# A change to a kernel

A Trainium2 kernel in raw Bass. Each change is traced through the code before it is run; then its result is given, and at the end why.

## The inputs

The reference program's inputs, by name, type and shape:

~~~text
x: float32 [1, 2048, 256]
ctx_768: float32 [1, 1601, 192]
L0_attn_Wr: float32 [1024, 256]
L0_attn_br: float32 [1024]
L0_attn_Wk: float32 [1024, 256]
L0_attn_bk: float32 [1024]
L0_attn_Wv: float32 [1024, 256]
L0_attn_bv: float32 [1024]
L0_attn_Wo: float32 [256, 1024]
L0_attn_bo: float32 [256]
L0_attn_time_decay: float32 [1024]
L0_attn_U: float32 [1024]
L0_xattn_ln1_g: float32 [256]
L0_xattn_ln1_b: float32 [256]
L0_xattn_ln2_g: float32 [192]
L0_xattn_ln2_b: float32 [192]
L0_xattn_Wq: float32 [256, 256]
L0_xattn_bq: float32 [256]
L0_xattn_Wk: float32 [192, 256]
L0_xattn_bk: float32 [256]
L0_xattn_Wv: float32 [192, 256]
L0_xattn_bv: float32 [256]
L0_xattn_Wo: float32 [256, 256]
L0_xattn_bo: float32 [256]
L0_ffn_w1: float32 [1024, 256]
L0_ffn_conv_w: float32 [1024, 1, 3]
L0_ffn_conv_b: float32 [1024]
L0_ffn_w2: float32 [256, 1024]
~~~

## The kernel

This version passes the check below. Parts that the changes do not touch are left out, as marked.

~~~python
import math
from contextlib import ExitStack
import concourse.bass as bass
from concourse import mybir
F32 = mybir.dt.float32
F16 = mybir.dt.float16
ALU = mybir.AluOpType
ACT = mybir.ActivationFunctionType
AX_X = mybir.AxisListType.X
P = 128
T, C, HC = 2048, 256, 1024
TK, D2, E = 1601, 192, 256
CH = 512
NCH = T // CH
TPC = CH // P
NT = T // P
KC = C // P
CT = HC // P
NU = NCH * CT
KT = -(-TK // P)
KTAIL = TK - (KT - 1) * P
NX = NCH * KT
DB = D2 - P
KEY_CHUNKS = [(k, min(CH, TK - k)) for k in range(0, TK, CH)]
XS = 16.0
WS = 64.0
PS = XS * WS
# ... lines 28 to 30 left out
_EPS = math.exp(-1 / 12)
EPS_RKV = (_EPS / 2.0, _EPS + 0.3 * 1 / 11, _EPS)
EXP_LO, EXP_HI = math.exp(-20.0), math.exp(10.0)
LN_SEED = 4
def bank_uses():
    last = len(KEY_CHUNKS) - 1
    def query(j):
# ... lines 38 to 49 stand in the diff
                plan.setdefault((j * KT + 9 + h, 0), []).append(("xqT", j - 1, h))
    plan.setdefault((KT + 10, 0), []).append(("wmean", 0, 0))
    plan[(NX + 1, 0)] = [("xqT", NCH - 1, h) for h in range(2)]
    n, table, used = 0, {}, {bank: 0 for bank in range(2, 6)}
    for spot in sorted(plan):
        table[spot] = []
        for use in plan[spot]:
# ... lines 57 to 61 left out
USES = bank_uses()
# ... lines 63 to 65 left out
def decoder_layer(nc, a, out):
    with ExitStack() as ctx:
        def sb(name, shape, dt=F32):
            return ctx.enter_context(nc.sbuf_tensor(name, shape, dt))
        xres = sb("xres", [P, NT, C])
# ... lines 71 to 73 left out
        cvec = sb("cvec", [P, C])
# ... lines 75 to 86 left out
        ffs = sb("ffs", [P, 12])
# ... lines 88 to 90 left out
        at = [0]
        def take(n, dt=F32):
            words = n if dt == F32 else n // 2
            v = reg[:, at[0]:at[0] + words]
            at[0] += words
            assert at[0] <= REG, at[0]
            return v if dt == F32 else v.bitcast(dt)
# ... lines 98 to 105 stand in the diff
        decw = take(HC, F16)
        ramp = take(T, F16)
        scratch0 = at[0]
# ... lines 109 to 117 left out
        at[0] = scratch0
# ... lines 119 to 130 left out
        v32 = take(2 * C).rearrange("p (k n) -> p k n", k=2)
        vrow = take(2 * C).rearrange("p (k n) -> p k n", k=2)
        vbias = take(C)
# ... lines 134 to 155 stand in the diff
        wrnd = take(KC * HC)
        assert at[0] <= XB
        at[0] = 0
        h2 = take(CT * T).rearrange("p (c n) -> p c n", c=CT)
        n16 = take(CT * T, F16).rearrange("p (c n) -> p c n", c=CT)
        habs = n16.rearrange("p c n -> p (c n)").bitcast(F32)[:, 0:2 * T].rearrange("p (b n) -> p b n", b=2)
        xqT = take(2 * KC * T, F16).rearrange("p (h k n) -> p h k n", h=2, k=KC)
# ... lines 163 to 168 left out
        xq32 = reg[:, xq0:xq0 + TPC * C].rearrange("p (t n) -> p t n", t=TPC)
        xqh = reg[:, xq0 + TPC * C:xq0 + 2 * TPC * C].bitcast(F16).rearrange("p (h t n) -> p h t n", h=2, t=TPC)
        ps = ctx.enter_context(nc.psum_tensor("ps", [P, 8, CH], F32))
        def ps16(bank):
            return ps[:, bank, :].bitcast(F16)
        def flat(bank, n=4):
            return ps[:, bank:bank + n, :].rearrange("p b n -> p (b n)")
        BR, BK, BV, BU, NBR, BKU, BVP = (cols[:, CT * i:CT * (i + 1)] for i in range(7))
        G1, B1, G2, B2, BQ, BKX, BVX, KB, QB, QKB, G1S, G2S = (xcols[:, 2 * i:2 * i + 2] for i in range(12))
        CB = xcols[:, 24:25]
# ... lines 179 to 182 left out
        S = Sems()
# ... lines 184 to 197 left out
        def used(eng, what, use):
            bank, n = WHERE[use]
            eng.wait_ge(S[f"bank{bank}_{what}"], n + 1)
        block = ctx.enter_context(nc.Block())
        @block.sync
        def _(eng):
# ... lines 204 to 223 left out
            eng.wait_ge(S["r_ps"], NU)
# ... lines 225 to 231 left out
        def _(eng):
            eng.memset(xtc[:, 0, :, 0:1], 0.0).then_inc(S["xt_zero"], 1)
            eng.memset(ctx32[:, KT - 1, :], 0.0).then_inc(S["ctx_zero"], 1)
            eng.memset(td32, 0.0).then_inc(S["td_zero"], 1)
            eng.memset(decw, 0.0).then_inc(S["td_zero"], 1)
# ... lines 237 to 245 left out
            eng.memset(kblk[:, :, 3, DB:P], 0.0).then_inc(S["ctx_zero"], 1)
            eng.wait_ge(S["ctx_zero"], 2)
            eng.memset(kblk[:, :, 3, DB:DB + 2], XS).then_inc(S["ctx_zero"], 1)
            for h, v in ((0, XS), (1, 0.0)):
                eng.memset(vals[:, h, :, C:C + 1], v).then_inc(S["ctx_zero"], 1)
            def interpolate_low(j, i):
# ... lines 252 to 257 stand in the diff
                    eng.memset(xtc[:, (NCH - 1) % 2, :, CH + 1:CH + 2], 0.0).then_inc(S["xt_zero"], 1)
                if u % CT == 1 and u < NU:
                    j = u // CT
                    eng.wait_ge(S["d_x"], 16 * NCH)
                    eng.wait_ge(S["d_rows"], 16 * 3)
                    for t in range(TPC * j, TPC * (j + 1)):
                        eng.tensor_tensor(xres[:, t], xres[:, t], bo_row[:, :], ALU.add).then_inc(S["x_plus_bo"], 1)
                if u < NU:
                    c, s = u % CT, u % NS
                    eng.wait_ge(S["cume_out"], u + 1)
                    eng.tensor_tensor(eu_b[:, s], cum_e[:, c, 0:CH], eu_b[:, s], ALU.add).then_inc(S["b_out"], 1)
                v = u - 2
                if 0 <= v < NU:
# ... lines 271 to 273 left out
                    eng.tensor_tensor(g16[1][:, v % 3], euv_a[:, v % NS], g16[0][:, v % 3], ALU.subtract).then_inc(S["glo"], 1)
                if u < NU:
                    eng.wait_ge(S["cumev_out"], u + 1)
# ... lines 277 to 282 stand in the diff
                for c in range(CT - POOL_TILES, CT):
                    eng.tensor_tensor(h2[:, c, cs], h2[:, c, cs], sbc[:, cs], ALU.mult).then_inc(S["m_pool"], 1)
        @block.scalar
        def _(eng):
# ... lines 287 to 303 left out
            def seeds(which, n, var, done, count):
                eng.wait_ge(S[var], count + 1)
                eng.activation(lnw[:, which, 1, 0:n], lnw[:, which, 0, 0:n], ACT.Ln).then_inc(S[done], 1)
                eng.wait_ge(S[done], 2 * count + 1)
                eng.activation(lnw[:, which, 1, 0:n], lnw[:, which, 1, 0:n], ACT.Exp, scale=-0.5).then_inc(S[done], 1)
            eng.wait_ge(S["ramp_made"], 1)
            eng.activation(ramp, ramp32, ACT.Copy, scale=XS).then_inc(S["ramp_ready"], 1)
            seeds(0, KT, "ctx_var", "ctx_seed", 0)
            for i in range(3):
                eng.wait_ge(S["d_wrkv"], 48)
                eng.activation(wrkv[0][:, i], w32[:, i], ACT.Copy, scale=WS).then_inc(S["w_hi"], 1)
            eng.wait_ge(S["d_wo"], 16)
            eng.activation(wo[0], wo32, ACT.Copy, scale=WS).then_inc(S["w_hi"], 1)
            eng.wait_ge(S["xw_scaled"], 2)
            eng.activation(qkw[:, 0], m232, ACT.Copy).then_inc(S["xw_hi"], 1)
            eng.activation(wvw[:, 0], v32, ACT.Copy).then_inc(S["xw_hi"], 1)
            for k in range(KT):
                eng.wait_ge(S["kt_ps"], k + 1)
                eng.activation(keysT[:, :, k * P:(k + 1) * P],
                               ps16(6 + k % 2)[:, 0:4 * P].rearrange("p (b n) -> p b n", b=4), ACT.Copy).then_inc(S["kt_ready"], 1)
            for k in range(KT):
                eng.wait_ge(S["v_sum"], k + 1)
                eng.activation(vals[:, 0, k, 0:C], vrow[:, k % 2], ACT.Copy).then_inc(S["v_hi"], 1)
            def interpolate(j, i):
# ... lines 328 to 332 left out
                eng.activation(xtmp, xtc[:, b, :, 2:CH + 2], ACT.Copy, scale=XS * (1.0 - EPS_RKV[i])).then_inc(S["xi_u"], 1)
            def interpolate_high(j, i):
                b, n = j % 2, 3 * j + i
                eng.wait_ge(S["xi_s"], n + 1)
                if j >= 2:
                    eng.wait_ge(S["r_ps"], CT * (j - 1))
                eng.activation(xi[0][:, b, i], xint[n % 2], ACT.Copy).then_inc(S["xi_hi"], 1)
            for i in range(3):
                interpolate(0, i)
# ... lines 342 to 349 stand in the diff
                    if u >= NS:
                        eng.wait_ge(S["d_done"], u - NS + 1)
                    eng.activation(eu_b[:, s], ps[:, bank], ACT.Exp, bias=BKU[:, c:c + 1], scale=1 / PS).then_inc(S["eu_out"], 1)
                v = u - 2
                if 0 <= v < NU:
# ... lines 355 to 358 left out
                    eng.activation(er_d[:, s2], er_d[:, s2], ACT.Exp, scale=-1.0).then_inc(S["r_out"], 1)
                if u < NU:
                    eng.wait_ge(S["kw_ps"], u + 1)
                    if u >= 2:
                        eng.wait_ge(S["cume_out"], u - 1)
                    eng.activation(e_sl[:, u % 2], ps[:, bank], ACT.Exp, bias=BK[:, c:c + 1], scale=1 / PS).then_inc(S["e_out"], 1)
                    eng.wait_ge(S["r_ps"], u + 1)
                    if u >= NS:
                        eng.wait_ge(S["g_out"], u - NS + 1)
                    eng.activation(er_d[:, s], ps[:, bank + 2], ACT.Exp, bias=NBR[:, c:c + 1], scale=-1 / PS).then_inc(S["er_out"], 1)
                if u >= CT and c == 5:
                    seeds(0, TPC, "y_var", "y_seed", u // CT - 1)
                if 0 <= v < NU:
# ... lines 372 to 374 left out
                    eng.activation(g16[0][:, v % 3], euv_a[:, v % NS], ACT.Copy).then_inc(S["ghi"], 1)
                if u < CT * (NCH - 1):
                    if 3 <= c < 6:
# ... lines 378 to 421 stand in the diff
                    s = n % 3
                    eng.wait_ge(S["s_ps"], n + 1)
                    if n >= 3:
                        eng.wait_ge(S["p_lo"], n - 2)
                    eng.activation(p32[:, s], ps[:, SCORE_BANK + n % 2], ACT.Exp, bias=ln64, scale=1 / PS).then_inc(S["p_out"], 1)
                    eng.wait_ge(S["p_out"], n + 1)
# ... lines 428 to 441 stand in the diff
                bank_step((n, 1))
            eng.wait_ge(S["w_tern"], 1)
            for c in range(CT + 1):
                if c < CT:
# ... lines 446 to 448 left out
                    eng.activation(cv[:, c % 2], flat(4 * (c % 2)), ACT.Identity, bias=ffc[:, c, 3:4],
                                   scale=ffc[:, c, 1:2]).then_inc(S["c_act"], 1)
# ... lines 451 to 457 left out
            for j in range(NCH):
                eng.wait_ge(S["sb_ps"], j + 1)
                eng.activation(sbc[:, j * CH:(j + 1) * CH], ps[:, 4 + j], ACT.Copy).then_inc(S["sb_out"], 1)
# ... lines 461 to 464 left out
        def _(eng):
            count = [0]
            def then(ins):
                count[0] += 1
                ins.then_inc(S["dve_step"], 1)
                eng.wait_ge(S["dve_step"], count[0])
            def ts(out, in0, s1, op0, s2=None, op1=None):
                if op1 is None:
                    return eng.tensor_scalar(out, in0, s1, None, op0)
                return eng.tensor_scalar(out, in0, s1, s2, op0, op1)
            def stt(out, in0, scalar, in1, op0, op1, **kw):
                return eng.scalar_tensor_tensor(out=out, in0=in0, scalar=scalar, in1=in1, op0=op0, op1=op1, **kw)
            def moments(which, tiles, var):
                n = len(tiles)
                for t, tile in enumerate(tiles):
                    last = eng.bn_stats(stats[:, which, t], tile)
                then(last)
                for t in range(n):
                    last = eng.bn_aggr(mv[:, which, t], stats[:, which, t])
                then(last)
                ts(lnw[:, which, 0, 0:n], mv[:, which, 0:n, 1], LN_EPS, ALU.add).then_inc(S[var], 1)
            def inv_sqrt(which, n, seed, count_, scale=1.0):
                w = lnw[:, which]
                eng.wait_ge(S[seed], 2 * count_ + 2)
                then(eng.tensor_tensor(w[:, 2, 0:n], w[:, 1, 0:n], w[:, 1, 0:n], ALU.mult))
                then(eng.tensor_tensor(w[:, 2, 0:n], w[:, 2, 0:n], w[:, 0, 0:n], ALU.mult))
                then(ts(w[:, 2, 0:n], w[:, 2, 0:n], -0.5 * scale, ALU.mult, 1.5 * scale, ALU.add))
                then(eng.tensor_tensor(w[:, 3, 0:n], w[:, 2, 0:n], w[:, 1, 0:n], ALU.mult))
            def normalise(out, in_, which, t):
                return ts(out, in_, mv[:, which, t, 0:1], ALU.subtract, lnw[:, which, 3, t:t + 1], ALU.mult)
# ... lines 495 to 508 left out
            eng.tensor_copy(tdp[:, 0:1], td32[:, 0:1]).then_inc(S["dec_ready"], 1)
# ... lines 510 to 558 left out
            stt(wo[1], wo32, WS, wo[0], ALU.mult, ALU.subtract).then_inc(S["w_ready"], 1)
            for k in range(KT):
# ... lines 561 to 563 left out
                stt(vrow[:, k % 2], ps[:, k % 4, 0:C], 1 / WS, vbias, ALU.mult, ALU.add).then_inc(S["v_sum"], 1)
                if k:
                    eng.wait_ge(S["v_hi"], k)
                    eng.tensor_tensor(vals[:, 1, k - 1, 0:C], vrow[:, (k - 1) % 2], vals[:, 0, k - 1, 0:C],
                                      ALU.subtract).then_inc(S["v_ready"], 1)
            eng.wait_ge(S["v_hi"], KT)
            eng.tensor_tensor(vals[:, 1, KT - 1, 0:C], vrow[:, (KT - 1) % 2], vals[:, 0, KT - 1, 0:C],
                              ALU.subtract).then_inc(S["v_ready"], 1)
            eng.wait_ge(S["v_ready"], KT)
            def interpolate(j, i):
                b, n = j % 2, 3 * j + i
                eng.wait_ge(S["xi_u"], n + 1)
                if n >= 2:
                    eng.wait_ge(S["xi_ready"], n - 1)
                stt(xint[n % 2], xtc[:, b, :, 0:CH], XS * EPS_RKV[i], xtmp, ALU.mult, ALU.add).then_inc(S["xi_s"], 1)
            for c_ in (cum_e, cum_ev):
                eng.memset(c_[:, :, 0:1], 0.0).then_inc(S["carry"], 1)
            for i in range(3):
                interpolate(0, i)
                eng.wait_ge(S["xi_hi"], i + 1)
                eng.tensor_tensor(xi[1][:, 0, i], xint[i % 2], xi[0][:, 0, i], ALU.subtract).then_inc(S["xi_ready"], 1)
            def y_out(j):
                eng.wait_ge(S["wo_ps"], CT * (j + 1))
                eng.wait_ge(S["x_plus_bo"], TPC * (j + 1))
                for h in range(2):
                    tiles = xres[:, TPC * j + 2 * h:TPC * j + 2 * h + 2].rearrange("p t n -> p (t n)")
                    stt(tiles, ps[:, 6 + h], 1 / PS, tiles, ALU.mult, ALU.add).then_inc(S["y_read"], 1)
            def y_moments(j):
                eng.wait_ge(S["y_read"], 2 * (j + 1))
                moments(0, [xres[:, TPC * j + t] for t in range(TPC)], "y_var")
            def x1_out(j):
                inv_sqrt(0, TPC, "y_seed", j)
                for t in range(TPC):
# ... lines 597 to 604 stand in the diff
                    s, vb = u % NS, 3 * (u % 2) + 1
                    eng.wait_ge(S["eu_out"], u + 1)
                    ts(eu_b[:, s], eu_b[:, s], EXP_HI, ALU.min, EXP_LO, ALU.max).then_inc(S["eu_clip"], 1)
                    eng.wait_ge(S["v_mm"], u + 1)
# ... lines 609 to 611 left out
                    stt(euv_a[:, s], ps[:, vb], BVP[:, c:c + 1], eu_b[:, s], ALU.add, ALU.mult).then_inc(S["euv_out"], 1)
                v = u - 1
                if 0 <= v < NU:
                    s = v % NS
                    eng.wait_ge(S["er_out"], v + 1)
                    eng.wait_ge(S["b_out"], v + 1)
                    stt(er_d[:, s], er_d[:, s], 1.0, eu_b[:, s], ALU.add, ALU.mult).then_inc(S["d_done"], 1)
                v = u - 2
                if 0 <= v < NU:
# ... lines 621 to 623 left out
                    stt(euv_a[:, s], euv_a[:, s], XS / PS, er_d[:, s], ALU.mult, ALU.mult).then_inc(S["g_out"], 1)
                if u < CT * (NCH - 1) and 3 <= c < 6:
                    interpolate(j + 1, c - 3)
                if u >= CT and u < NU and c == 4:
# ... lines 628 to 633 stand in the diff
                    eng.wait_ge(S["e_clip"], u + 1)
                    if u >= 2:
                        eng.wait_ge(S["cumev_out"], u - 1)
                    stt(ev_sl[:, u % 2], ps[:, vb], BVP[:, c:c + 1], e_sl[:, u % 2], ALU.add, ALU.mult).then_inc(S["ev_out"], 1)
# ... lines 638 to 644 left out
                    eng.tensor_tensor_scan(cum_e[:, c, 1:CH + 1], e_sl[:, u % 2], e_sl[:, u % 2], cum_e[:, c, 0:1],
                                           ALU.add, ALU.bypass).then_inc(S["cume_out"], 1)
# ... lines 647 to 697 stand in the diff
                then(ts(qsc[:, 0, 0:TPC], qsc[:, 0, 0:TPC], 1e-5, ALU.max))
                eng.reciprocal(qsc[:, 1, 0:TPC], qsc[:, 0, 0:TPC])
                then(ts(qsc[:, 2, 0:TPC], qsc[:, 0, 0:TPC], XS / QMAX, ALU.mult))
                then(ts(qsc[:, 1, 0:TPC], qsc[:, 1, 0:TPC], QMAX, ALU.mult))
                if j:
                    eng.wait_ge(S["xq_lo"], j)
                for t in range(TPC):
                    last = ts(xq32[:, t], rows[:, t], qsc[:, 1, t:t + 1], ALU.mult, RND, ALU.add)
                then(last)
                then(ts(xq32, xq32, RND, ALU.subtract, QMAX, ALU.min))
# ... lines 708 to 717 stand in the diff
                    then(ts(wrnd, raw, ffs[:, 4 + m:5 + m], ALU.mult, RND, ALU.add))
                elif i % 3 == 1:
# ... lines 720 to 729 stand in the diff
                for t in range(TPC):
                    tile = xres[:, TPC * j + t]
                    last = stt(tile, ps[:, t, 0:C], rsum[:, t:t + 1], tile, ALU.mult, ALU.add)
                last.then_inc(S["pv_read"], 1)
                eng.wait_ge(S["pv_read"], j + 1)
                moments(0, [xres[:, TPC * j + t] for t in range(TPC)], "x2_var")
            def x2_out(j):
                inv_sqrt(0, TPC, "x2_seed", j)
                for t in range(TPC):
                    tile = xres[:, TPC * j + t]
                    last = normalise(tile, tile, 0, t)
                last.then_inc(S["x2_done"], 1)
# ... lines 742 to 768 stand in the diff
                    eng.tensor_reduce(ffs[:, 1:2], w2raw, AX_X, ALU.add, apply_absolute_value=True).then_inc(S["w_sum"], 1)
                if j == 2 and 7 <= k < 13:
                    weight_step(k - 7)
# ... lines 772 to 778 stand in the diff
            last.then_inc(S["w_tern"], 1)
            eng.wait_ge(S["w_tern"], 1)
            eng.memset(hmax, 0.0).then_inc(S["hm_dv"], 1)
            for c in range(CT + 1):
                if c < CT:
# ... lines 784 to 786 left out
                    stt(y[:, 1:T], h[:, 0:T - 1], ffc[:, c, 0:1], y[:, 1:T], ALU.mult, ALU.add).then_inc(S["c_dv"], 1)
                    eng.wait_ge(S["c_dv"], 2 * c + 1)
                    stt(y[:, 0:T - 1], h[:, 1:T], ffc[:, c, 2:3], y[:, 0:T - 1], ALU.mult, ALU.add).then_inc(S["c_dv"], 1)
# ... lines 790 to 806 left out
            for j in range(NCH):
# ... lines 808 to 814 left out
                eng.tensor_scalar(n16[:, CT - POOL_TILES:CT, cs], h2[:, CT - POOL_TILES:CT, cs], RND, RND,
                                  ALU.add, ALU.subtract).then_inc(S["n_ready"], 1)
# ... lines 817 to 830 left out
        def _(eng):
            def mm(out_, lhsT, rhs, start, stop, loose=False):
                return eng.matmul(out_, lhsT, rhs, start=start, stop=stop, skip_group_check=loose)
# ... lines 834 to 870 left out
            for k in range(KT):
                eng.wait_ge(S["kt_ready"], k + 1)
                if k >= 4:
                    eng.wait_ge(S["v_sum"], k - 3)
# ... lines 875 to 880 left out
                mm(dst, parts[2][0:DB], wvw[0:DB, 1, 1], False, True).then_inc(S["v_ps"], 1)
            def product(bank, i, u, done, need):
                j, c = divmod(u, CT)
                if c == 0:
                    eng.wait_ge(S["xi_ready"], need)
                if u == 0:
                    eng.wait_ge(S["w_ready"], 3)
                cs = slice(c * P, (c + 1) * P)
                n = 0
                for k in range(KC):
                    for hw, hx in ((0, 0), (0, 1), (1, 0)):
                        last = mm(ps[:, bank], wrkv[hw][:, i, k, cs], xi[hx][:, j % 2, i, k], n == 0, n == 5)
                        n += 1
                last.then_inc(S[done], 1)
            def through_wo(u):
                j, c = divmod(u, CT)
                eng.wait_ge(S["glo"], u + 1)
                if u == 0:
                    eng.wait_ge(S["w_ready"], 4)
                if c == 0 and j:
                    eng.wait_ge(S["y_read"], 2 * j)
                for t in range(TPC):
                    dst = ps[:, 6 + t // 2, (t % 2) * C:(t % 2 + 1) * C]
                    q = slice(t * P, (t + 1) * P)
                    for n, (hg, hw) in enumerate(((0, 0), (0, 1), (1, 0))):
# ... lines 906 to 932 stand in the diff
                    if n:
                        eng.wait_ge(S[f"bank{bank}_read"], n)
                    if kind == "zT":
                        eng.wait_ge(S["z_lo"], j + 1)
                        for k in range(KC):
                            for t in range(TPC):
                                last = eng.transpose(ps16(bank)[:, k * CH + t * P:k * CH + (t + 1) * P],
                                                     zh[:, i, t, k * P:(k + 1) * P], ident16[:, :])
                    elif kind == "qk":
                        for h in range(2):
                            used(eng, "read", ("zT", j, h))
                        m = 0
                        for k in range(KC):
                            for hw, hx in ((0, 0), (0, 1), (1, 0)):
                                last = mm(ps[:, bank], qkw[:, hw, k, i * P:(i + 1) * P], zT[:, hx, k], m == 0, m == 5)
                                m += 1
                    elif kind == "peak":
                        t, (kc,) = i, kc
                        k0, w = KEY_CHUNKS[kc]
                        eng.wait_ge(S["q_hi"], 2 * j + 2)
                        q = slice(t * P, (t + 1) * P)
                        mm(ps[:, bank, 0:w], qT[:, b, 0, q], keysT[:, 0, k0:k0 + w], True, False)
                        last = mm(ps[:, bank, 0:w], qT[:, b, 2, q], keysT[:, 2, k0:k0 + w], False, True)
                    elif kind == "shift":
                        eng.wait_ge(S["shift_ready"], j + 1)
                        for t in range(TPC):
                            last = eng.transpose(ps16(bank)[:, t * P:(t + 1) * P], shift16[:, t], ident16[:, :])
                    elif kind == "xqT":
                        eng.wait_ge(S["xq_lo"], j + 1)
                        for k in range(KC):
                            for t in range(TPC):
                                last = eng.transpose(ps16(bank)[:, k * CH + t * P:k * CH + (t + 1) * P],
                                                     xqh[:, i, t, k * P:(k + 1) * P], ident16[:, :])
                    elif kind == "wmean":
# ... lines 967 to 972 stand in the diff
                if k == 0:
                    eng.wait_ge(S["q_lo"], 2 * j + 2)
                    used(eng, "read", ("shift", j, 0))
# ... lines 976 to 979 left out
                last.then_inc(S["s_ps"], 1)
            def weigh(n):
# ... lines 982 to 984 left out
                eng.wait_ge(S["p_lo"], n + 1)
                if k == 0 and j:
                    eng.wait_ge(S["pv_read"], j)
                for t in range(TPC):
                    q = slice(t * P, (t + 1) * P)
                    for m, (hp, hv) in enumerate(((0, 0), (0, 1), (1, 0))):
# ... lines 991 to 998 stand in the diff
                    bank_step((n, 0))
                if n >= 2:
                    weigh(n - 2)
                bank_step((n, 1))
            bank_step((NX + 1, 0))
            for bank, n in USED.items():
                eng.wait_ge(S[f"bank{bank}_read"], n)
            eng.wait_ge(S["w_tern"], 1)
            eng.wait_ge(S["p_out"], NX)
# ... lines 1008 to 1028 left out
            for j in range(NCH):
                eng.wait_ge(S["n_ready"], j + 1)
                for t in range(TPC):
                    dst = ps[:, j + 4 * (t // 2), (t % 2) * C:(t % 2 + 1) * C]
                    tok = slice(j * CH + t * P, j * CH + (t + 1) * P)
                    for c in range(CT):
# ... lines 1035 to 1040 stand in the diff
    import numpy as _np
    import concourse.bacc as _bacc
    from concourse import mybir as _mybir
    from concourse.bass_utils import run_bass_kernel_spmd as _run
    g = {n: _np.asarray(v) for n, v in inputs.items()}
    at, xa, ff = "L0_attn_", "L0_xattn_", "L0_ffn_"
# ... lines 1047 to 1072 left out
~~~

## The check

Each version is built for the chip and then run in the instruction-level simulator with its race detector on. The run must end, and the outputs must be finite and agree with the reference within bounds. A version can fail by a data race, a semaphore race, a deadlock, NaN or inf, wrong values, a read of memory that it has not written, or a refusal by the build. The simulator fills memory that was never written with NaN and refuses most reads of bytes that still belong to an earlier tile.

## Change 1, to the kernel above

~~~diff
--- before.py
+++ after.py
@@ -38,12 +38,13 @@
         return ([[("zT", j, h)] for h in range(2)] + [[("qk", j, m)] for m in range(2)]
                 + [[("peak", j, t, kc)] if kc < last - 1 else [("peak", j, t, kc), ("peak", j, t, last)]
                    for t in range(TPC) for kc in range(last)] + [[("shift", j, 0)]])
-    plan = {(-1, 0): sum(query(0), [])}
+    first = query(0)
+    plan = {(-2, 0): sum(first[:2], []), (-2, 1): sum(first[2:4], []), (-1, 0): sum(first[4:-1], []), (-1, 1): first[-1]}
     for j in range(NCH):
         if j + 1 < NCH:
             spots = [(k, h) for k in range(3, KT) for h in range(2)]
             uses = query(j + 1)
-            for spot, use in zip(spots[:len(uses) - 1] + [(KT - 1, 1)], uses):
+            for spot, use in zip(spots[:len(uses) - 1] + [(KT - 1, 0)], uses):
                 plan.setdefault((j * KT + spot[0], spot[1]), []).extend(use)
         if j:
             for h in range(2):
@@ -98,8 +99,10 @@
         wrkv = [take(3 * KC * HC, F16).rearrange("p (i k n) -> p i k n", i=3, k=KC) for _ in range(2)]
         wo = [take(CT * C, F16).rearrange("p (k n) -> p k n", k=CT) for _ in range(2)]
         xtc = take(2 * KC * (CH + 2)).rearrange("p (b k n) -> p b k n", b=2, k=KC)
+        xi0 = at[0]
         xi_all = take(2 * 2 * 3 * KC * CH, F16)
         xi = [xi_all.rearrange("p (h b i k n) -> p h b i k n", h=2, b=2, i=3, k=KC)[:, h] for h in range(2)]
+        xtt0 = at[0]
         xtt = take(2 * KC * CH)
         xtmp, xsum = (xtt.rearrange("p (w k n) -> p w k n", w=2, k=KC)[:, w] for w in range(2))
         xint = [xsum, w1q[:, :, :].rearrange("p k n -> p (k n)").bitcast(F32).rearrange("p (k n) -> p k n", k=KC)]
@@ -134,22 +137,24 @@
         wvw = take(2 * 2 * C, F16).rearrange("p (h k n) -> p h k n", h=2, k=2)
         ramp32 = xtt
         kblk = xi_all[:, 0:KT * 4 * P].rearrange("p (k b n) -> p k b n", k=KT, b=4)
-        XB = 8192
-        at[0] = XB
-        q64 = take(2 * CH).rearrange("p (k n) -> p k n", k=2)
-        qT = take(2 * 4 * CH, F16).rearrange("p (b k n) -> p b k n", b=2, k=4)
+        at[0] = XB = 8192
         z1 = take(TPC * C).rearrange("p (t n) -> p t n", t=TPC)
         zh = take(2 * TPC * C, F16).rearrange("p (h t n) -> p h t n", h=2, t=TPC)
+        at[0] = xi0
+        qT = take(2 * 4 * CH, F16).rearrange("p (b k n) -> p b k n", b=2, k=4)
+        q64 = take(2 * CH).rearrange("p (k n) -> p k n", k=2)
+        p32 = take(3 * CH).rearrange("p (s n) -> p s n", s=3)
+        p16 = [take(3 * CH, F16).rearrange("p (s n) -> p s n", s=3) for _ in range(2)]
+        assert at[0] <= xtt0
+        at[0] = xtt0
         zT = take(2 * KC * CH, F16).rearrange("p (h k n) -> p h k n", h=2, k=KC)
         cprod = take(C)
         peak = take(TPC * 4).rearrange("p (t n) -> p t n", t=TPC)
         cm = take(8 * TPC).rearrange("p (w t) -> p w t", w=8)
         shift16 = take(TPC * P, F16).rearrange("p (t n) -> p t n", t=TPC)
-        p32 = take(3 * CH).rearrange("p (s n) -> p s n", s=3)
-        p16 = [take(3 * CH, F16).rearrange("p (s n) -> p s n", s=3) for _ in range(2)]
         rsum = take(TPC)
         ln64 = take(4)[:, 0:1]
-        assert at[0] <= scratch0
+        assert at[0] <= xtt0 + 2 * KC * CH
         at[0] = 0
         w1raw = take(KC * HC)
         w2raw = take(CT * C)
@@ -252,6 +257,9 @@
                 n = 3 * j + i
                 eng.wait_ge(S["xi_hi"], n + 1)
                 eng.tensor_tensor(xi[1][:, j % 2, i], xint[n % 2], xi[0][:, j % 2, i], ALU.subtract).then_inc(S["xi_ready"], 1)
+            def z_low(j):
+                eng.wait_ge(S["z_hi"], j + 1)
+                eng.tensor_tensor(zh[:, 1], z1, zh[:, 0], ALU.subtract).then_inc(S["z_lo"], 1)
             for u in range(NU + 2):
                 if u == CT * (NCH - 2):
                     eng.wait_ge(S["xi_s"], 3 * (NCH - 2))
@@ -277,6 +285,20 @@
                     eng.tensor_tensor(euv_a[:, s], cum_ev[:, c, 0:CH], euv_a[:, s], ALU.add).then_inc(S["a_out"], 1)
                 if u < CT * (NCH - 1) and 3 <= u % CT < 6:
                     interpolate_low(u // CT + 1, u % CT - 3)
+                if u == NU - 1:
+                    z_low(0)
+            for n in range(NX):
+                j, k = divmod(n, KT)
+                s = n % 3
+                eng.wait_ge(S["p_hi"], n + 1)
+                if n >= 3:
+                    eng.wait_ge(S["pv_ps"], n - 2)
+                eng.tensor_tensor(p16[1][:, s], p32[:, s], p16[0][:, s], ALU.subtract).then_inc(S["p_lo"], 1)
+                if k == 1 and j + 1 < NCH:
+                    z_low(j + 1)
+                if k == 6 and j:
+                    eng.wait_ge(S["xq_hi"], j)
+                    eng.tensor_tensor(xqh[:, 1], xq32, xqh[:, 0], ALU.subtract).then_inc(S["xq_lo"], 1)
             for j in range(NCH):
                 eng.wait_ge(S["sb_out"], j + 1)
                 cs = slice(j * CH, (j + 1) * CH)
@@ -342,8 +364,44 @@
                 interpolate_high(0, i)
             eng.wait_ge(S["colprep"], 3)
             eng.wait_ge(S["v_ready"], KT)
+            def bank_step(spot):
+                for bank, n, kind, j, i, *kc in USES.get(spot, ()):
+                    b = j % 2
+                    if kind in ("peak", "wmean"):
+                        continue
+                    eng.wait_ge(S[f"bank{bank}_filled"], n + 1)
+                    if kind == "zT":
+                        eng.activation(zT[:, i], ps16(bank).rearrange("p (k n) -> p k n", k=KC), ACT.Copy).then_inc(S[f"bank{bank}_read"], 1)
+                    elif kind == "qk":
+                        if 2 * j + i >= 2:
+                            eng.wait_ge(S["q_lo"], 2 * j + i - 1)
+                        eng.activation(q64[:, i], ps[:, bank], ACT.Identity, bias=QKB[:, i:i + 1], scale=WS / PS).then_inc(S[f"bank{bank}_read"], 1)
+                        eng.wait_ge(S[f"bank{bank}_read"], n + 1)
+                        if j >= 2:
+                            eng.wait_ge(S["s_ps"], KT * (j - 1))
+                        eng.activation(qT[:, b, 2 * i], q64[:, i], ACT.Copy).then_inc(S["q_hi"], 1)
+                    elif kind == "shift":
+                        eng.activation(qT[DB:P, b, 3], ps16(bank)[DB:P, 0:CH], ACT.Copy).then_inc(S[f"bank{bank}_read"], 1)
+                    elif kind == "xqT":
+                        eng.activation(xqT[:, i, :, j * CH:(j + 1) * CH],
+                                       ps16(bank).rearrange("p (k n) -> p k n", k=KC), ACT.Copy).then_inc(S[f"bank{bank}_read"], 1)
+            def z_high(j):
+                eng.wait_ge(S["z_out"], TPC * (j + 1))
+                if j:
+                    for h in range(2):
+                        used(eng, "filled", ("zT", j - 1, h))
+                eng.activation(zh[:, 0], z1, ACT.Copy).then_inc(S["z_hi"], 1)
+            def xq_high(j):
+                eng.wait_ge(S["xq_out"], j + 1)
+                if j:
+                    for h in range(2):
+                        used(eng, "filled", ("xqT", j - 1, h))
+                eng.activation(xqh[:, 0], xq32, ACT.Copy).then_inc(S["xq_hi"], 1)
             for u in range(NU + 2):
                 c = u % CT
+                if u == NU + 1:
+                    bank_step((-2, 0))
+                    bank_step((-2, 1))
                 if u < NU:
                     s, bank = u % NS, 3 * (u % 2)
                     eng.wait_ge(S["k_ps"], u + 1)
@@ -378,44 +436,13 @@
                         interpolate_high(u // CT + 1, c - 3)
                     if 2 <= c < 5:
                         interpolate(u // CT + 1, c - 2)
-            seeds(0, TPC, "y_var", "y_seed", NCH - 1)
+                if u == NU - 3:
+                    seeds(1, TPC, "q_var", "q_seed", 0)
+                if u == NU - 1:
+                    z_high(0)
+            bank_step((-1, 0))
+            bank_step((-1, 1))
             eng.wait_ge(S["p_const"], 2)
-            def bank_step(spot):
-                for bank, n, kind, j, i, *kc in USES.get(spot, ()):
-                    b = j % 2
-                    if kind in ("peak", "wmean"):
-                        continue
-                    eng.wait_ge(S[f"bank{bank}_filled"], n + 1)
-                    if kind == "zT":
-                        eng.activation(zT[:, i], ps16(bank).rearrange("p (k n) -> p k n", k=KC), ACT.Copy).then_inc(S[f"bank{bank}_read"], 1)
-                    elif kind == "qk":
-                        if 2 * j + i >= 2:
-                            eng.wait_ge(S["q_lo"], 2 * j + i - 1)
-                        eng.activation(q64[:, i], ps[:, bank], ACT.Identity, bias=QKB[:, i:i + 1], scale=WS / PS).then_inc(S[f"bank{bank}_read"], 1)
-                        eng.wait_ge(S[f"bank{bank}_read"], n + 1)
-                        if j >= 2:
-                            eng.wait_ge(S["s_ps"], KT * (j - 1))
-                        eng.activation(qT[:, b, 2 * i], q64[:, i], ACT.Copy).then_inc(S["q_hi"], 1)
-                    elif kind == "shift":
-                        eng.activation(qT[DB:P, b, 3], ps16(bank)[DB:P, 0:CH], ACT.Copy).then_inc(S[f"bank{bank}_read"], 1)
-                    elif kind == "xqT":
-                        eng.activation(xqT[:, i, :, j * CH:(j + 1) * CH],
-                                       ps16(bank).rearrange("p (k n) -> p k n", k=KC), ACT.Copy).then_inc(S[f"bank{bank}_read"], 1)
-            def z_high(j):
-                eng.wait_ge(S["z_out"], TPC * (j + 1))
-                if j:
-                    for h in range(2):
-                        used(eng, "filled", ("zT", j - 1, h))
-                eng.activation(zh[:, 0], z1, ACT.Copy).then_inc(S["z_hi"], 1)
-            def xq_high(j):
-                eng.wait_ge(S["xq_out"], j + 1)
-                if j:
-                    for h in range(2):
-                        used(eng, "filled", ("xqT", j - 1, h))
-                eng.activation(xqh[:, 0], xq32, ACT.Copy).then_inc(S["xq_hi"], 1)
-            seeds(1, TPC, "q_var", "q_seed", 0)
-            z_high(0)
-            bank_step((-1, 0))
             for n in range(NX + 2):
                 j, k = divmod(n, KT)
                 if n < NX:
@@ -428,14 +455,18 @@
                     if n >= 3:
                         eng.wait_ge(S["pv_ps"], n - 2)
                     eng.activation(p16[0][:, s], p32[:, s], ACT.Copy).then_inc(S["p_hi"], 1)
-                if k == 1 and j:
-                    seeds(0, TPC, "x2_var", "x2_seed", j - 1)
-                if k == 0 and j + 1 < NCH:
-                    seeds(1, TPC, "q_var", "q_seed", j + 1)
+                if n == 1:
+                    seeds(0, TPC, "y_var", "y_seed", NCH - 1)
                 if k == 1 and j + 1 < NCH:
                     z_high(j + 1)
-                if k == 5 and j:
+                if k == 2 and j:
+                    seeds(0, TPC, "x2_var", "x2_seed", j - 1)
+                if k == 6 and j:
                     xq_high(j - 1)
+                if k == Z_EARLY and j + 2 < NCH:
+                    seeds(1, TPC, "q_var", "q_seed", j + 2)
+                if n == 0:
+                    seeds(1, TPC, "q_var", "q_seed", 1)
                 if n == NX + 1:
                     xq_high(NCH - 1)
                 bank_step((n, 0))
@@ -597,8 +628,48 @@
                     tile = xres[:, TPC * j + t]
                     last = normalise(tile, tile, 0, t)
                 last.then_inc(S["x1_done"], 1)
+            def z_moments(j):
+                eng.wait_ge(S["x1_done"], j + 1)
+                moments(1, [xres[:, TPC * j + t] for t in range(TPC)], "q_var")
+            def z_rows(j):
+                inv_sqrt(1, TPC, "q_seed", j, XS)
+                if j:
+                    eng.wait_ge(S["z_lo"], j)
+                for t in range(TPC):
+                    normalise(z1[:, t], xres[:, TPC * j + t], 1, t).then_inc(S["z_out"], 1)
+                eng.wait_ge(S["z_out"], TPC * (j + 1))
+                for t in range(TPC):
+                    then(stt(cprod, z1[:, t], 1.0, cvec[:, :], ALU.mult, ALU.mult, accum_out=cm[:, 0, t:t + 1]))
+            def bank_step(spot):
+                for bank, n, kind, j, i, *kc in USES.get(spot, ()):
+                    b = j % 2
+                    if kind == "qk":
+                        eng.wait_ge(S["q_hi"], 2 * j + i + 1)
+                        h = P if i == 0 else DB
+                        eng.tensor_tensor(qT[0:h, b, 2 * i + 1], q64[0:h, i], qT[0:h, b, 2 * i], ALU.subtract).then_inc(S["q_lo"], 1)
+                    elif kind == "peak":
+                        t, (kc,) = i, kc
+                        eng.wait_ge(S[f"bank{bank}_filled"], n + 1)
+                        eng.tensor_reduce(peak[:, t, kc:kc + 1], ps[:, bank, 0:KEY_CHUNKS[kc][1]], AX_X, ALU.max).then_inc(S[f"bank{bank}_read"], 1)
+                        if (t, kc) == (TPC - 1, len(KEY_CHUNKS) - 1):
+                            for kc_ in range(len(KEY_CHUNKS)):
+                                used(eng, "read", ("peak", j, t, kc_))
+                            then(eng.tensor_reduce(cm[:, 1], peak, AX_X, ALU.max))
+                            then(ts(cm[:, 2], cm[:, 0], CB, ALU.add))
+                            then(eng.tensor_tensor(cm[:, 3], cm[:, 1], cm[:, 2], ALU.add))
+                            then(eng.tensor_tensor(cm[:, 4], cm[:, 2], cm[:, 3], ALU.subtract))
+                            then(ts(cm[:, 5], cm[:, 4], 1 / XS, ALU.mult))
+                            then(eng.tensor_copy(shift16[:, :, DB], cm[:, 5]))
+                            eng.tensor_tensor(shift16[:, :, DB + 1], cm[:, 5], shift16[:, :, DB], ALU.subtract).then_inc(S["shift_ready"], 1)
+                    elif kind == "wmean":
+                        eng.wait_ge(S[f"bank{bank}_filled"], n + 1)
+                        then(ts(ffs[:, 2:4], ps[:, bank, 0:2], 1.0 / (HC * C), ALU.mult, 1e-5, ALU.max))
+                        eng.reciprocal(ffs[:, 4:6], ffs[:, 2:4]).then_inc(S[f"bank{bank}_read"], 1)
             for u in range(NU + 2):
                 j, c = divmod(u, CT)
+                if u == NU + 1:
+                    bank_step((-2, 0))
+                    bank_step((-2, 1))
                 if u >= CT and u < NU and c == 4:
                     y_out(j - 1)
                 if u < NU:
@@ -628,6 +699,14 @@
                     y_moments(j - 1)
                 if u >= CT and u < NU and c == 6:
                     x1_out(j - 1)
+                if u == NU - 4:
+                    z_moments(0)
+                    eng.wait_ge(S["xi_ready"], 3 * NCH)
+                    then(eng.memset(shift16, 0.0))
+                    eng.memset(ln64, math.log(WS)).then_inc(S["p_const"], 1)
+                    eng.memset(rsum, 0.0).then_inc(S["p_const"], 1)
+                if u == NU - 2:
+                    z_rows(0)
                 if u < NU:
                     eng.wait_ge(S["e_out"], u + 1)
                     ts(e_sl[:, u % 2], e_sl[:, u % 2], EXP_HI, ALU.min, EXP_LO, ALU.max).then_inc(S["e_clip"], 1)
@@ -647,51 +726,6 @@
                     eng.wait_ge(S["ev_out"], u + 1)
                     eng.tensor_tensor_scan(cum_ev[:, c, 1:CH + 1], ev_sl[:, u % 2], ev_sl[:, u % 2], cum_ev[:, c, 0:1],
                                            ALU.add, ALU.bypass).then_inc(S["cumev_out"], 1)
-            y_out(NCH - 1)
-            y_moments(NCH - 1)
-            x1_out(NCH - 1)
-            then(eng.memset(shift16, 0.0))
-            eng.memset(ln64, math.log(WS)).then_inc(S["p_const"], 1)
-            eng.memset(rsum, 0.0).then_inc(S["p_const"], 1)
-            eng.wait_ge(S["x1_done"], NCH)
-            def z_moments(j):
-                moments(1, [xres[:, TPC * j + t] for t in range(TPC)], "q_var")
-            def z_rows(j):
-                inv_sqrt(1, TPC, "q_seed", j, XS)
-                for t in range(TPC):
-                    normalise(z1[:, t], xres[:, TPC * j + t], 1, t).then_inc(S["z_out"], 1)
-                eng.wait_ge(S["z_out"], TPC * (j + 1))
-                for t in range(TPC):
-                    then(stt(cprod, z1[:, t], 1.0, cvec[:, :], ALU.mult, ALU.mult, accum_out=cm[:, 0, t:t + 1]))
-            def z_low(j):
-                eng.wait_ge(S["z_hi"], j + 1)
-                eng.tensor_tensor(zh[:, 1], z1, zh[:, 0], ALU.subtract).then_inc(S["z_lo"], 1)
-                eng.wait_ge(S["z_lo"], j + 1)
-            def bank_step(spot):
-                for bank, n, kind, j, i, *kc in USES.get(spot, ()):
-                    b = j % 2
-                    if kind == "qk":
-                        eng.wait_ge(S["q_hi"], 2 * j + i + 1)
-                        h = P if i == 0 else DB
-                        eng.tensor_tensor(qT[0:h, b, 2 * i + 1], q64[0:h, i], qT[0:h, b, 2 * i], ALU.subtract).then_inc(S["q_lo"], 1)
-                    elif kind == "peak":
-                        t, (kc,) = i, kc
-                        eng.wait_ge(S[f"bank{bank}_filled"], n + 1)
-                        eng.tensor_reduce(peak[:, t, kc:kc + 1], ps[:, bank, 0:KEY_CHUNKS[kc][1]], AX_X, ALU.max).then_inc(S[f"bank{bank}_read"], 1)
-                        if (t, kc) == (TPC - 1, len(KEY_CHUNKS) - 1):
-                            for kc_ in range(len(KEY_CHUNKS)):
-                                used(eng, "read", ("peak", j, t, kc_))
-                            then(eng.tensor_reduce(cm[:, 1], peak, AX_X, ALU.max))
-                            then(ts(cm[:, 2], cm[:, 0], CB, ALU.add))
-                            then(eng.tensor_tensor(cm[:, 3], cm[:, 1], cm[:, 2], ALU.add))
-                            then(eng.tensor_tensor(cm[:, 4], cm[:, 2], cm[:, 3], ALU.subtract))
-                            then(ts(cm[:, 5], cm[:, 4], 1 / XS, ALU.mult))
-                            then(eng.tensor_copy(shift16[:, :, DB], cm[:, 5]))
-                            eng.tensor_tensor(shift16[:, :, DB + 1], cm[:, 5], shift16[:, :, DB], ALU.subtract).then_inc(S["shift_ready"], 1)
-                    elif kind == "wmean":
-                        eng.wait_ge(S[f"bank{bank}_filled"], n + 1)
-                        then(ts(ffs[:, 2:4], ps[:, bank, 0:2], 1.0 / (HC * C), ALU.mult, 1e-5, ALU.max))
-                        eng.reciprocal(ffs[:, 4:6], ffs[:, 2:4]).then_inc(S[f"bank{bank}_read"], 1)
             def quantise_rows(j):
                 rows = xres[:, TPC * j:TPC * (j + 1)]
                 then(eng.tensor_reduce(qsc[:, 0, 0:TPC], rows, AX_X, ALU.max, apply_absolute_value=True))
@@ -708,10 +742,6 @@
                 for t in range(TPC):
                     last = ts(xq32[:, t], xq32[:, t], qsc[:, 2, t:t + 1], ALU.mult)
                 last.then_inc(S["xq_out"], 1)
-            def quantise_low(j):
-                eng.wait_ge(S["xq_hi"], j + 1)
-                eng.tensor_tensor(xqh[:, 1], xq32, xqh[:, 0], ALU.subtract).then_inc(S["xq_lo"], 1)
-                eng.wait_ge(S["xq_lo"], j + 1)
             def weight_step(i):
                 raw, dst, m = ((w1raw, w1q, 0), (w2raw, w2q, 1))[i // 3]
                 if i % 3 == 0:
@@ -720,10 +750,10 @@
                     then(ts(wrnd, wrnd, RND, ALU.subtract, 1.0, ALU.min))
                 else:
                     then(ts(dst[:, :, :].rearrange("p k n -> p (k n)"), wrnd, -1.0, ALU.max))
-            z_moments(0)
-            z_rows(0)
-            z_low(0)
             bank_step((-1, 0))
+            bank_step((-1, 1))
+            y_out(NCH - 1)
+            y_moments(NCH - 1)
             def pv_out(j):
                 eng.wait_ge(S["pv_ps"], KT * (j + 1))
                 then(eng.reciprocal(rsum, ps[:, 0:TPC, C]))
@@ -742,27 +772,20 @@
                 eng.wait_ge(S["x2_done"], j + 1)
             for n in range(NX + 2):
                 j, k = divmod(n, KT)
-                bank_step((n, 0)) if n < NX else None
-                if n < NX:
-                    s = n % 3
-                    eng.wait_ge(S["p_hi"], n + 1)
-                    if n >= 3:
-                        eng.wait_ge(S["pv_ps"], n - 2)
-                    eng.tensor_tensor(p16[1][:, s], p32[:, s], p16[0][:, s], ALU.subtract).then_inc(S["p_lo"], 1)
+                if n == 0:
+                    z_moments(1)
+                    x1_out(NCH - 1)
+                if k == 0 and j + 1 < NCH:
+                    z_rows(j + 1)
                 if k == 1 and j:
                     pv_out(j - 1)
-                if k == 0 and j + 1 < NCH:
-                    z_moments(j + 1)
-                if k == 1 and j + 1 < NCH:
-                    z_rows(j + 1)
-                if k == 2 and j:
+                if k == 3 and j:
                     x2_out(j - 1)
-                if k == 2 and j + 1 < NCH:
-                    z_low(j + 1)
-                if k == 3 and j:
+                if k == 4 and j:
                     quantise_rows(j - 1)
-                if k == 6 and j:
-                    quantise_low(j - 1)
+                bank_step((n, 0))
+                if k == Z_EARLY and j + 2 < NCH:
+                    z_moments(j + 2)
                 if j == 1 and k == 8:
                     eng.wait_ge(S["d_w1"], 32)
                     eng.tensor_reduce(ffs[:, 0:1], w1raw, AX_X, ALU.add, apply_absolute_value=True)
@@ -772,7 +795,8 @@
                 bank_step((n, 1))
             x2_out(NCH - 1)
             quantise_rows(NCH - 1)
-            quantise_low(NCH - 1)
+            eng.wait_ge(S["xq_hi"], NCH)
+            eng.tensor_tensor(xqh[:, 1], xq32, xqh[:, 0], ALU.subtract).then_inc(S["xq_lo"], 1)
             eng.wait_ge(S["d_fc"], 16)
             for c in range(CT):
                 last = ts(ffc[:, c, 0:3], ffc[:, c, 0:3], ffs[:, 2:3], ALU.mult, 1 / XS, ALU.mult)
@@ -906,27 +930,6 @@
                         last = mm(dst, g16[hg][:, u % 3, q], wo[hw][:, c], c == 0 and n == 0 and t % 2 == 0,
                                   c == CT - 1 and n == 2, loose=True)
                 last.then_inc(S["wo_ps"], 1)
-            eng.wait_ge(S["dec_ready"], 1)
-            eng.wait_ge(S["ramp_ready"], 1)
-            eng.wait_ge(S["v_sum"], KT)
-            for u in range(NU + LAG):
-                if u < NU:
-                    j, c = divmod(u, CT)
-                    bank = 3 * (u % 2)
-                    if u >= 2:
-                        eng.wait_ge(S["e_out"], u - 1)
-                    product(bank, 1, u, "k_ps", 3 * j + 2)
-                    if u >= 2:
-                        eng.wait_ge(S["ev_out"], u - 1)
-                    product(bank + 1, 2, u, "v_mm", 3 * j + 3)
-                    if u >= 2:
-                        eng.wait_ge(S["er_out"], u - 1)
-                    product(bank + 2, 0, u, "r_ps", 3 * j + 1)
-                    eng.wait_ge(S["eu_out"], u + 1)
-                    mm(ps[:, bank], decw[0:96, c * P:(c + 1) * P], ramp[0:96, j * CH:(j + 1) * CH], False, True,
-                       loose=True).then_inc(S["kw_ps"], 1)
-                if u >= LAG:
-                    through_wo(u - LAG)
             def bank_step(spot):
                 for bank, n, kind, j, i, *kc in USES.get(spot, ()):
                     b = j % 2
@@ -967,6 +970,37 @@
                         eng.wait_ge(S["w_sum"], 1)
                         last = mm(ps[:, bank, 0:2], ones32[:, :], ffs[:, 0:2], True, True)
                     last.then_inc(S[f"bank{bank}_filled"], 1)
+            eng.wait_ge(S["dec_ready"], 1)
+            eng.wait_ge(S["ramp_ready"], 1)
+            eng.wait_ge(S["v_sum"], KT)
+            for u in range(NU):
+                j, c = divmod(u, CT)
+                bank = 3 * (u % 2)
+                if u >= 2:
+                    eng.wait_ge(S["e_out"], u - 1)
+                product(bank, 1, u, "k_ps", 3 * j + 2)
+                if u >= 2:
+                    eng.wait_ge(S["ev_out"], u - 1)
+                product(bank + 1, 2, u, "v_mm", 3 * j + 3)
+                if u >= 2:
+                    eng.wait_ge(S["er_out"], u - 1)
+                product(bank + 2, 0, u, "r_ps", 3 * j + 1)
+                eng.wait_ge(S["eu_out"], u + 1)
+                mm(ps[:, bank], decw[0:96, c * P:(c + 1) * P], ramp[0:96, j * CH:(j + 1) * CH], False, True,
+                   loose=True).then_inc(S["kw_ps"], 1)
+                if u >= LAG:
+                    through_wo(u - LAG)
+            eng.wait_ge(S["e_out"], NU)
+            eng.wait_ge(S["er_out"], NU)
+            bank_step((-2, 0))
+            through_wo(NU - 4)
+            through_wo(NU - 3)
+            eng.wait_ge(S["ev_out"], NU)
+            bank_step((-2, 1))
+            through_wo(NU - 2)
+            bank_step((-1, 0))
+            through_wo(NU - 1)
+            bank_step((-1, 1))
             def scores(n):
                 j, k = divmod(n, KT)
                 b, w = j % 2, (KTAIL if k == KT - 1 else P)
@@ -991,8 +1025,7 @@
                         last = mm(ps[:, t, 0:C + 1], p16[hp][0:w, s, q], vals[0:w, hv, k], k == 0 and m == 0,
                                   k == KT - 1 and m == 2)
                 last.then_inc(S["pv_ps"], 1)
-            eng.wait_ge(S["x1_done"], NCH)
-            bank_step((-1, 0))
+            eng.wait_ge(S["y_read"], 2 * NCH)
             for n in range(NX + 2):
                 if n < NX:
                     scores(n)
@@ -1035,6 +1068,7 @@
                         last = mm(dst, n16[:, c, tok], w2q[:, c], c == 0, c == CT - 1)
                 last.then_inc(S["o_ps"], 1)
 POOL_TILES = 2
+Z_EARLY = 11
 LAG = 4
 _OUT_SHAPE = (1, T, C)
 def kernel(**inputs):
~~~

### Trace

1. Inventory, in diff order.
   - bank_uses: key (-1,0) becomes (-2,0), (-2,1), (-1,0), (-1,1); the later shift moves from (KT-1,1) to (KT-1,0).
   - Buffers: z1/zh at XB=8192; qT, q64, p32, p16 over `xi_all`; zT, cprod, peak, cm, shift16, rsum, ln64 over `xtt`.
   - Pool: `z_low`, p16 low halves (`p_lo`), `xq_lo`.
   - Scalar: helpers moved up; `seeds` and `z_high(0)` inside the gate loop; seeds in the attention loop moved to other k.
   - Vector: z_moments(0), constants and z_rows(0) inside the gate loop; `z_low` and `quantise_low` removed; attention steps moved to other k.
   - Tensor: bank_step moved up, interleaved with the last four through_wo; the `x1_done` wait becomes `y_read`.
   - Constant Z_EARLY = 11.

2. Space. wrkv takes 2·3072 words and wo 2·1024, so xtc starts at 8192. xtc holds 2·2·514 = 2056 words, so xi0 = 10248. z1+zh take 2048 and end at 10240, inside xtc. xi_all holds 6144 words, so xtt0 = 16392. qT 2048 + q64 1024 + p32 1536 + p16 1536 = 6144, exactly up to xtt0. zT 1024 + 256 + 16 + 32 + 256 + 4 + 4 = 1592, under 2048. Both asserts hold.

3. Is xtt or xtc still read when overwritten? The vector engine at u=28 runs `eng.wait_ge(S["xi_ready"], 3 * NCH)`, so 12. The low halves come from three vector instructions for chunk 0 and nine Pool ones, the last at u=21. Each follows xi_hi, which follows xi_s, which follows xi_u. At 12 all reads of xtc, xtmp and xsum are over; shift16, ln64, rsum at u=28 and z1, cprod at u=30 come after. Closed by that wait.

4. Is xi still read when q64/qT land? The tensor engine reads xi until product 31. The qk matmuls are issued after it, and the Trainium skill's TensorE page says matmuls complete in program order. The scalar engine writes q64 only after `bank{bank}_filled` of qk. No conflict is left there.

5. PSUM at the hand-over. Unit 30 uses banks 0, 1, 2 and unit 31 uses 3, 4, 5. Before (-2,0) the tensor engine waits `e_out` 32 and `er_out` 32, which frees 0, 3, 2, 5; banks 1 and 4 are freed by `ev_out` 32 before (-2,1). Whether the two zT uses avoid bank 4 rests on the bank choice, in lines left out. Scores are held by `y_read` 8, after y_out(3).

6. Does the gate tail lock up? Vector z_moments(0) at u=28 needs x1_done 1, raised earlier. Scalar seeds at u=29 give q_seed 2; vector z_rows(0) at u=30 gives z_out 4; scalar z_high(0) at u=31; Pool z_low(0) after its u=31 work, including low half 29. Tensor zT follows z_lo 1, then through_wo(28) and (29) need glo 29 and 30, made by Pool at u=30 and 31. Scalar at u=33 reads zT and qk; vector at u=33 makes q_lo. Scalar writing g16 for v=31 needs through_wo(28), already issued. through_wo(31) needs glo 32 from Pool at u=33, which nothing later blocks. This part runs through.

7. Start of the attention loop. Vector n=0: z_moments(1) raises q_var to 2; x1_out(3) waits y_seed 8. Scalar n=0: p work, then `seeds(1, TPC, "q_var", "q_seed", 1)`. Scalar n=1: p work, y seeds (count 3, giving 8), then z_high(1), waiting z_out 8. Vector x1_out(3) then proceeds, then z_rows(1) with q_seed 4 and z_lo 1. Pool n=1 follows with z_low(1). No cycle: tensor scores(1) needs none of these.

8. p low halves on Pool. Pool n writes slot n%3 after p_hi n+1 and pv_ps n-2; scalar p32 at n waits p_lo n-2. p32 and p16 are SBUF, so Pool may touch them. `xq_lo` gets 1..3 from Pool at n=19, 32, 45 and the fourth from the vector engine, after quantise_rows(3) has waited xq_lo 3. Its increments are therefore ordered.

9. Middle trip, j=1. Vector pv_out(0) at n=14 raises x2_var to 1. Scalar `if k == 2 and j: seeds(0, TPC, "x2_var", "x2_seed", j - 1)` fires at n=15, raising x2_seed to 2. Vector x2_out(0) at n=16 (k=3) waits 2·0+2 = 2. quantise_rows(0) at n=17; xq_high(0) on scalar at n=19. Consistent. The early q seeds at k=11 (counts 2 and 3 at n=11 and 24) match z_moments at the same n and z_rows at n=13 and 26.

10. Last trips. NX = 4·13 = 52, and both loops are `range(NX + 2)`, so n runs 0..53. divmod(52,13) = (4,0) and divmod(53,13) = (4,1). Vector at n=53 has k=1, j=4 and runs pv_out(3), raising x2_var to 4. Does the scalar engine supply the matching seeds? The condition k == 2 with j = 4 needs n = 54, which does not occur. The removed line used k == 1, met at n=53. The new line fires only at n=15, 28, 41, with counts 0, 1, 2, so x2_seed stops at 2·3 = 6.

11. Is there another source? At n=53 the scalar engine has only `if n == NX + 1: xq_high(NCH - 1)` and the bank steps, with the body printed in full; afterwards it goes to `eng.wait_ge(S["w_tern"], 1)`. Vector after the loop calls `x2_out(NCH - 1)`, whose inv_sqrt executes `eng.wait_ge(S[seed], 2 * count_ + 2)` with count_ = 3, so 8. With 6 it never passes. quantise_rows(3) then never runs, xq_out stays at 3, and scalar xq_high(3) waits for 4 for ever. Tensor waits at (53,0) for xq_lo 4. Any seeds hidden after the scalar loop would sit behind xq_high(3) and could not break this.

12. Weighing. The overlays, the gate tail and the semaphore hand-offs close as far as printed; the early bank choice remains a possible but unshown concern. The missing fourth x2 seed is certain on every schedule: the vector engine needs x2_seed 8 and only 6 increments exist. The forecast is a deadlock at the end of attention.

Verdict before the run: it deadlocks (chance of passing: 3 in 100).

### Result

The version deadlocked.

~~~text
DeadlockException: Deadlock detected!
simulate(): machine quiescent with 41 timeline(s) still parked — deadlock:
  core 0 I-1647: parked on SemWait { wait: SyncWait { sync_type: semaphore, id: 204, ant_name: Some("xq_out"), wait_mode: sem_ge_imm, wait_value: Some(4), wait_reg: None }, receive_overhead_ns: 4 }
  core 0 I-3390: parked on SemWait { wait: SyncWait { sync_type: semaphore, id: 199, ant_name: Some("x2_seed"), wait_mode: sem_ge_imm, wait_value: Some(8), wait_reg: None }, receive_overhead_ns: 7 }
  core 0 I-536: parked on SemWait { wait: SyncWait { sync_type: semaphore, id: 215, ant_name: Some("sb_out"), wait_mode: sem_ge_imm, wait_value: Some(1), wait_reg: None }, receive_overhead_ns: 35 }
[cut]
~~~

## Trying a fix

Steps 10 and 11 found this: I-3390 is the vector `x2_seed` wait for 8, I-1647 the scalar `xq_out` wait for 4; I-536's `sb_out` wait lies downstream. The message is cut. A repair must supply the fourth x2 seeds before `xq_high(NCH - 1)`.

~~~diff
--- before.py
+++ after.py
@@ -469,4 +469,5 @@
                     seeds(1, TPC, "q_var", "q_seed", 1)
                 if n == NX + 1:
+                    seeds(0, TPC, "x2_var", "x2_seed", NCH - 1)
                     xq_high(NCH - 1)
                 bank_step((n, 0))
~~~

At n=53 the scalar engine waits `x2_var` 4, raised by `pv_out(3)` in the vector trip of the same n, which needs only `weigh(51)`. Seeds with count 3 bring `x2_seed` to 8, so `x2_out(3)` and `quantise_rows(3)` run and `xq_out` reaches 4. No buffer moves. The remaining risk is a fault hidden behind the deadlock: feed-forward buffers laid over the moved tiles. A pass is likely. Chance of passing: 83 in 100.

The patched version passed the check.

The run confirms the patch under the check, but the patched version was not run on a chip. The patch cures the fault: it supplies the missing fourth set of seeds and leaves the seeds of the other trips at k == 2. It adds no wait beyond what `seeds` needs and gives up no part of the change. The forecast's doubt about the early bank choice rested on left-out lines.

## Why change 1 failed

The deciding rule is that a wait above the sum of all increments never passes; it follows from the code and the message. Before the change, the test `if k == 1 and j:` was still met on the last drain trip, so the scalar engine gave every chunk its seeds. The Trainium skill's page on debugging hangs lists unsatisfiable semaphore waits as a cause, so a chip would hang too (not run).

The trace in hindsight. The forecast was right. Step 10 decided it, by finding that k == 2 with j = 4 "needs n = 54, which does not occur", and step 11 ruled out another source of the seeds and followed the loss to two of the three waits that the message prints, `x2_seed` 8 and `xq_out` 4. Step 5 left the early bank choice open on left-out lines, and the g16 slot wait in step 6 also lies in such lines. The patched version passed the check with only the seeds added, so neither place failed in the simulator.

To carry over. When a change moves one stage of a software-pipelined loop to a later step, recompute the last trip on each engine: the drain trips of `range(NX + 2)` must still reach the new step, or the final increment needs its own line.
